# Two cross-attention layers with gated expert feed-forward blocks and layer norm

A Trainium2 kernel in raw Bass, and a series of changes to it. Each change is traced through the code, then its result is given.

The kernel runs two layers over eight batches of 100 tokens. Each layer normalises, projects queries, keys and values, attends with 16 heads, adds the output product, and passes the result through gated experts. Weights and activations are split into fp16 high and low halves, so that a matmul is the sum of three products. The sync queue loads weights and stacks queries and keys, the tensor engine fills `psum`, the scalar engine makes most of the high halves, and the vector engine and gpsimd make the low ones. Much of the working memory lies in one `arena`, and every hand-over between engines is ordered by a counting semaphore such as `w_split`, `proj_ps`, `wf_in` or `fw_split`.

## The inputs

The reference program's inputs, by name, type and shape:

~~~text
x: float32 [8, 100, 512]
ctx_1024: float32 [8, 722, 512]
L0_xattn_w_q: float32 [512, 512]
L0_xattn_w_k: float32 [512, 512]
L0_xattn_w_v: float32 [512, 512]
L0_xattn_w_o: float32 [512, 512]
L0_ffn_gate_w: float32 [8, 512]
L0_ffn_balance_bias: float32 [8]
L0_ffn_w1: float32 [8, 1024, 512]
L0_ffn_w2: float32 [8, 512, 1024]
L1_xattn_Wq: float32 [512, 512]
L1_xattn_bq: float32 [512]
L1_xattn_Wk: float32 [512, 512]
L1_xattn_bk: float32 [512]
L1_xattn_Wv: float32 [512, 512]
L1_xattn_bv: float32 [512]
L1_xattn_Wo: float32 [512, 512]
L1_xattn_bo: float32 [512]
L1_ffn_Wg: float32 [8, 512]
L1_ffn_ln_scale: float32 [8, 512]
L1_ffn_ln_bias: float32 [8, 512]
L1_ffn_W1: float32 [8, 512, 128]
L1_ffn_b1: float32 [8, 128]
L1_ffn_W2: float32 [8, 128, 512]
L1_ffn_b2: float32 [8, 512]
~~~

## The kernel

This version passes the check below. Parts that the changes do not touch are left out, as marked.

~~~python
from contextlib import ExitStack
import concourse.bass as bass
import numpy as np
from concourse import mybir
NB, TQ, D = 8, 100, 512
NT = NB * TQ
NK = 722
NH, DH = 16, 32
NE = 8
HID0 = 1024
HID1 = 128
P = 128
C = D // P
HALF_K = NK // 2
HALF_T = NT // 2
KT_TILES = -(-NK // P)
LAST_K = NK - (KT_TILES - 1) * P
HT = HID0 // P
W_SCALE = 256.0
UNSCALE = 1.0 / W_SCALE
Q_UNSCALE = UNSCALE / float(np.sqrt(DH))
LN_EPS = 1e-5
def key_rows(t):
    return LAST_K if t == KT_TILES - 1 else P
UNITS = [("V", 0), ("K", 0, 0), ("K", 0, 1), ("V", 1), ("K", 1, 0), ("V", 2), ("K", 1, 1),
         ("K", 2, 0), ("V", 3), ("K", 2, 1), ("V", 4), ("K", 3, 0), ("V", 5), ("K", 3, 1)]
NU = len(UNITS)
STEPS = NH + 2
K_UNIT = {(u[1], u[2]): n for n, u in enumerate(UNITS) if u[0] == "K"}
PAIR_LAST = [K_UNIT[(1, 1)], K_UNIT[(3, 1)]]
# ... lines 31 to 40 left out
PASSES_AT = pass_steps()
ENDS_AT = [[u for u, c, k in step if (c, k) == (C - 1, 2)] for step in PASSES_AT]
# ... lines 43 to 45 left out
def build(nc, a):
    fp32, fp16, u32 = mybir.dt.float32, mybir.dt.float16, mybir.dt.uint32
    ALU = mybir.AluOpType
    ACT = mybir.ActivationFunctionType
    AX = mybir.AxisListType
    ctx = ExitStack()
    with ctx:
        def sb(name, shape, dt=fp32):
            return ctx.enter_context(nc.sbuf_tensor(name, shape, dt))
        def sem(name):
            return ctx.enter_context(nc.semaphore(name))
# ... lines 57 to 61 left out
        QT = xTf[:, :, :].rearrange("p c t -> p (c t)").bitcast(fp16).rearrange(
            "p (s c t) -> p s c t", s=2, c=C)
        W = sb("W", [P, 4, 2, C, D], fp16)
# ... lines 65 to 85 left out
        AREA = 28144
        arena = sb("arena", [P, AREA])
        at = [0]
        def part(words, dt=fp32):
            v = arena[:, at[0]:at[0] + words]
            at[0] += words
            return v if dt == fp32 else v.bitcast(dt)
        ctxF = part(C * NK).rearrange("p (c n) -> p c n", c=C)
        ctxH = [part(C * NK, fp16).rearrange("p (s c n) -> p s c n", s=2, c=C) for _ in range(2)]
        KT = part(C * NK, fp16).rearrange("p (s g n) -> p s g n", s=2, g=C)
        kst_at = at[0]
        Kst = part(NH * NK // 2, fp16).rearrange("p (h n) -> p h n", h=NH)
        V = [part(KT_TILES * NH * DH, fp16).rearrange("p (t h s d) -> p t h s d", t=KT_TILES, h=NH, s=2)
# ... lines 99 to 103 left out
        PT = [part(KT_TILES * P, fp16).rearrange("p (s t q) -> p s t q", s=2, t=KT_TILES) for _ in range(2)]
        assert at[0] <= AREA
        def stage_at(words):
            return arena[:, words:words + C * D].rearrange("p (c n) -> p c n", c=C)
# ... lines 108 to 140 left out
        psum = ctx.enter_context(nc.psum_tensor("psum", [P, 8, 512], fp32))
        S_BANK, T_BANK, O_BANK, J_BANK = 0, 2, 4, 6
        hidden_bias = psum[:, O_BANK, NB * NE:NB * NE + NE]
        LOGITS_OUT = (15, 20)
        SPREAD_BANKS = (O_BANK + 1, J_BANK + 1)
# ... lines 146 to 156 left out
        ctx_in, ctx_begun, ctx_hi, ctx_split = sem("ctx_in"), sem("ctx_begun"), sem("ctx_hi"), sem("ctx_split")
        ctx0_hi = sem("ctx0_hi")
        proj_ps, proj_hi, proj_lo = sem("proj_ps"), sem("proj_hi"), sem("proj_lo")
        scores, maxed, probs = sem("scores"), sem("maxed"), sem("probs")
        probsT, pt_hi, pt_lo = sem("probsT"), sem("pt_hi"), sem("pt_lo")
        pv, norm_chain, attn_rows, attn_out = sem("pv"), sem("norm_chain"), sem("attn_rows"), sem("attn_out")
        o_ps, o_add = sem("o_ps"), sem("o_add")
        g_ps, g_pre, g_exp, g_chain, g_done = sem("g_ps"), sem("g_pre"), sem("g_exp"), sem("g_chain"), sem("g_done")
        comb_ps, comb_out = sem("comb_ps"), sem("comb_out")
        wf_in, fw_hi, fw_split = sem("wf_in"), sem("fw_hi"), sem("fw_split")
        h_ps, h_act, h_mul, h_hi, h_lo = sem("h_ps"), sem("h_act"), sem("h_mul"), sem("h_hi"), sem("h_lo")
        y_ps, y_mul, y_add = sem("y_ps"), sem("y_mul"), sem("y_add")
        yt_ps, x_new = sem("yt_ps"), sem("x_new")
        b2_in, b2_hi, b2_split = sem("b2_in"), sem("b2_hi"), sem("b2_split")
        mask_ps, mask_out = sem("mask_ps"), sem("mask_out")
        bh_ps, bh_out, w1m_hi = sem("bh_ps"), sem("bh_out"), sem("w1m_hi")
        out_written = sem("out_written")
        OT_AT = {2 * k: k for k in range(NB - 1)}
        PROD_AT = {2 * k + 2 + i: (k, i) for k in range(NB - 1) for i in range(2)}
        ADD_AT = {2 * k + 4: k for k in range(NB - 1)}
        MOMENTS_AT = {2 * k + 5: k for k in range(NB - 1)}
        APPLY_AT = {2 * k + 6: k for k in range(6)}
        LNT_AT = {2 * k + 7: k for k in range(6)}
        def weight_chunks_at(s, layer, b):
            if b == NB - 2 and 4 <= s < 8:
                return [(layer, 3, s - 4)]
            if b == NB - 2 and layer == 0 and 8 <= s < 12:
                return [(1, 2, s - 8)]
            if b == NB - 1 and layer == 0 and 3 <= s < 11:
                return [(1, (s - 3) // C, (s - 3) % C)]
            return []
        def expert_chunks_at(s, layer, b):
            if layer == 0 and b == NB - 1 and 12 <= s < 16:
                return [s - 12]
            return []
        def expert_blocks_at(s, layer, b):
            if layer == 1 and b == NB - 1 and 3 <= s < 11:
                return [(n // NE, n % NE) for n in range(4 * (s - 3), 4 * (s - 2))]
            return []
        W_ORDER = ((0, 1, 2, 3), (2, 0, 1, 3))
        def w_count(layer, k, c):
            return 16 * layer + 4 * W_ORDER[layer].index(k) + c + 1
        def head(gb, par, h):
            return (gb, par, h) if h >= 0 else (gb - 1, 1 - par, h + NH)
        block = ctx.enter_context(nc.Block())
        @block.sync
        def _(sp):
            def load_weights(layer, k):
                sp.dma_start(Wf[layer][k], a[("wk", "wv", "wq", "wo")[k] + str(layer)]).then_inc(w_in[k], 16)
            def apart():
                sp.wait_ge(x_in, 16)
            def load_ctx(b):
                sp.dma_start(ctxF[:, :, :], a["ctx"][bass.ds(b, 1), :, :, :].rearrange("o p c n -> p (o c) n"))\
                    .then_inc(ctx_in, 16)
            def stack_q(b, par):
                for r in range(3):
                    for j in range(4):
                        src = QT[32 * j:32 * j + 32, r // 2, :, bass.ds(b * TQ, TQ)]
                        sp.dma_start(Qst[par][32 * r:32 * r + 32, j:NH:4, :], src).then_inc(qst_in[par], 16)
            def stack_k(gb, pair):
                sp.wait_ge(proj_lo, gb * NU + PAIR_LAST[pair] + 1)
                for r in range(3):
                    for j in range(4):
                        sp.dma_start(Kst[32 * r:32 * r + 32, 8 * pair + j:8 * pair + 8:4, :],
                                     KT[32 * j:32 * j + 32, r % 2, 2 * pair:2 * pair + 2, :])\
                            .then_inc(kst_in[pair], 16)
            sp.dma_start(ctxF[:, :, :], a["ctx"][0]).then_inc(ctx_in, 16)
            load_weights(0, 0)
# ... lines 225 to 240 left out
            for layer in range(2):
                g0 = layer * NB
                if layer == 1:
                    sp.wait_ge(fw_split, 2 * NE)
                    load_ctx(0)
                sp.wait_ge(ctx_split, g0 + 1)
                load_ctx(1)
                if layer == 1:
                    sp.wait_ge(y_ps, 2 * C * NE)
                    sp.dma_start(boB[0:TQ, :], a["bo"].partition_broadcast(TQ)).then_inc(bo_in, 16)
                stack_k(g0, 0)
                sp.wait_ge(q_lo, 8 * layer + 8)
                stack_q(0, 0)
                stack_k(g0, 1)
                def next_stacks(b, gb, par, between=lambda: None):
                    stack_q(b + 1, 1 - par)
                    stack_k(gb + 1, 0)
                    between()
                    stack_k(gb + 1, 1)
                with sp.Fori(0, 3) as i:
                    for par in range(2):
                        b, gb = 2 * i + par, g0 + 2 * i + par
                        sp.wait_ge(ctx_split, gb + 2)
                        apart()
                        load_ctx(b + 2)
                        next_stacks(b, gb, par)
                sp.wait_ge(ctx_split, g0 + NB)
                load_weights(layer, 3)
                if layer == 0:
                    sp.wait_ge(proj_ps, (NB - 1) * NU)
                    load_weights(1, 2)
                def next_weights():
                    sp.wait_ge(w_split, w_count(layer, 3, 3))
                    if layer == 0:
                        load_weights(1, 0)
                    else:
                        sp.wait_ge(proj_ps, (g0 + NB - 1) * NU)
                        sp.dma_start(wf, a["w1_1"]).then_inc(wf_in, 16)
                next_stacks(NB - 2, g0 + NB - 2, 0, next_weights)
                sp.wait_ge(proj_ps, (g0 + NB) * NU)
                if layer == 0:
                    load_weights(1, 1)
                    sp.wait_ge(w_split, w_count(1, 0, 3))
                    sp.dma_start(wf, a["w1_0"][0]).then_inc(wf_in, 16)
                    sp.wait_ge(fw_split, 1)
                    sp.dma_start(wf, a["w2_0"][0]).then_inc(wf_in, 16)
                    with sp.Fori(1, NE) as e:
                        sp.wait_ge(fw_split, 2 * e)
                        apart()
                        sp.dma_start(wf, a["w1_0"][bass.ds(e, 1), :, :].rearrange("o p n -> p (o n)"))\
                            .then_inc(wf_in, 16)
                        sp.wait_ge(fw_split, 2 * e + 1)
                        apart()
                        sp.dma_start(wf, a["w2_0"][bass.ds(e, 1), :, :].rearrange("o p n -> p (o n)"))\
                            .then_inc(wf_in, 16)
                else:
                    sp.dma_start(b2f[0:NE, :], a["b2"]).then_inc(b2_in, 16)
                    sp.wait_ge(fw_split, 2 * NE + 1)
                    sp.wait_ge(bh_ps, 1)
                    sp.dma_start(wf, a["w2_1"]).then_inc(wf_in, 16)
            for b in range(NB):
                sp.wait_ge(x_new, NB + b + 1)
                sp.dma_start(a["out"][:, b, :], x[0:TQ, b, :]).then_inc(out_written, 16)
            sp.wait_ge(out_written, 16 * NB)
        @block.gpsimd
        def _(pool):
            def split_ctx(gb, par):
                pool.wait_ge(ctx_in, 16 * (gb + 1))
                pool.sem_inc(ctx_begun, 1)
                nc.gpsimd.tensor_copy(ctxH[par][:, 0, :, :], ctxF[:, :, :]).then_inc(ctx_hi, 1)
                pool.wait_ge(ctx_hi, gb)
                nc.gpsimd.tensor_tensor(ctxH[par][:, 1, :, :], ctxF[:, :, :], ctxH[par][:, 0, :, :], ALU.subtract)\
                    .then_inc(ctx_split, 1)
            def norm_root(n, b):
                pool.wait_ge(ln_var, NB * n + b + 1)
                nc.gpsimd.tensor_tensor(rstd[0:TQ, b:b + 1], ve[0:TQ, b:b + 1], mhalf[0:TQ, :], ALU.pow)\
                    .then_inc(ln_rs, 1)
            def norm_roots(n):
                pool.wait_ge(ln_var, NB * n + NB)
                nc.gpsimd.tensor_tensor(rstd[0:TQ, :], ve[0:TQ, :], mhalf[0:TQ, :].broadcast_to([TQ, NB]), ALU.pow)\
                    .then_inc(ln_rs, NB)
            def rescale(weights):
                nc.gpsimd.tensor_scalar(weights, weights, W_SCALE, None, ALU.mult).then_inc(w_scaled, 1)
            def weight_scale(layer, k, c):
                pool.wait_ge(w_in[k], 16 * (layer + 1))
                rescale(Wf[layer][k][:, c, :])
            def w1_scale(k):
                pool.wait_ge(wf_in, 16)
                rescale(wf1[:, k, :])
            def weight_low(layer, k, c):
                pool.wait_ge(w_hi, w_count(layer, k, c))
                nc.gpsimd.tensor_tensor(W[:, k, 1, c, :], Wf[layer][k][:, c, :], W[:, k, 0, c, :], ALU.subtract)\
                    .then_inc(w_split, 1)
            def w1_low(k):
                pool.wait_ge(fw_hi, k + 1)
                ins = nc.gpsimd.tensor_tensor(w1[:, 1, k, :], wf1[:, k, :], w1[:, 0, k, :], ALU.subtract)
                if k == C - 1:
                    ins.then_inc(fw_split, 1)
            pool.wait_ge(const_set, 1)
            for layer in range(2):
                g0 = layer * NB
                if layer == 1:
                    pool.wait_ge(h_ps, 2 * HT * NE)
                    split_ctx(g0, 0)
                norm_roots(2 * layer)
                split_ctx(g0 + 1, 1)
                with pool.Fori(0, 3) as i:
                    for par in range(2):
                        gb = g0 + 2 * i + par
                        pool.wait_ge(proj_ps, (gb + 1) * NU)
                        split_ctx(gb + 2, par)
                for s in range(STEPS):
                    for chunk in weight_chunks_at(s + 1, layer, NB - 1):
                        weight_scale(*chunk)
                    for k in expert_chunks_at(s + 1, layer, NB - 1):
                        w1_scale(k)
                    for chunk in weight_chunks_at(s, layer, NB - 1):
                        weight_low(*chunk)
                    for k in expert_chunks_at(s, layer, NB - 1):
                        w1_low(k)
                    if s in MOMENTS_AT:
                        norm_root(2 * layer + 1, MOMENTS_AT[s])
                norm_root(2 * layer + 1, NB - 1)
        @block.tensor
        def _(pe):
            mm = nc.tensor.matmul
            def bank(k, rows, cols):
                return psum[0:rows, k, 0:cols]
            def rows_transpose(k, b, done):
                for c in range(C):
                    last = nc.tensor.transpose(psum[:, k, c * TQ:(c + 1) * TQ],
                                               tok[0:TQ, b, c * P:(c + 1) * P], ident[0:TQ, 0:TQ])
                last.then_inc(done, 1)
            def three(out, lhs, rhs, first=True, last=True, passes=range(3)):
                n = len(lhs)
                for c in range(n):
                    for k in passes:
                        l_, r_ = lhs[c][k == 2], rhs[c][k == 1]
                        ins = mm(out, l_, r_, start=first and c == 0 and k == 0,
                                 stop=last and c == n - 1 and k == 2)
                return ins
            def xT_of(c, cols):
                return tuple(xT[:, s, c, cols] for s in range(2))
            def queries(layer, us):
                for u in us:
                    g, half = u // 2, u % 2
                    if u == 0:
                        pe.wait_ge(w_split, w_count(layer, 2, 3))
                        pe.wait_ge(ts_lo, NB * 2 * layer + NB)
                    if u >= 2:
# ... lines 391 to 399 left out
            def project(layer, gb, par, u, c, passes=range(3), static_first=False):
                begins = c == 0 and passes[0] == 0
                if begins:
                    if u == 0:
                        pe.wait_ge(ctx_split, gb + 1)
                    if static_first and u < 2:
                        if u == 0:
                            pe.wait_ge(w_split, w_count(layer, 1, 3))
                        if layer == 1:
                            pe.wait_ge(y_mul, 2 * C * NE)
                    else:
                        pe.wait_ge(proj_lo, gb * NU + u - 1)
                k = J_BANK + u % 2
                ends = dict(first=c == 0, last=c == C - 1, passes=passes)
# ... lines 414 to 431 left out
                if c == C - 1 and passes[-1] == 2:
                    ins.then_inc(proj_ps, 1)
            def score(gb, par, h, first):
                if h % 8 == 0:
# ... lines 436 to 452 left out
            def values(gb, par, h):
                if h == 0:
                    pe.wait_ge(proj_lo, (gb + 1) * NU)
                pe.wait_ge(pt_lo, 2 * (gb * NH + h + 1))
                half, k = h // 8, h % 8
# ... lines 458 to 465 left out
            def output_transpose(layer, k):
# ... lines 467 to 470 left out
                elif k == 0:
                    pe.wait_ge(proj_lo, NB * (layer + 1) * NU)
                else:
                    pe.wait_ge(ot_lo, NB * layer + k)
# ... lines 475 to 479 left out
            def output_product(layer, k, half):
                if k == 0 and half == 0:
                    pe.wait_ge(w_split, w_count(layer, 3, 3))
                if half == 0:
                    pe.wait_ge(ot_lo, NB * layer + k + 1)
# ... lines 485 to 563 left out
            def mask_rows():
                pe.wait_ge(bh_out, 1)
                pe.wait_ge(ts_lo, 4 * NB)
                for half in range(2):
                    for k in range(4):
                        last = mm(psum[0:NE, O_BANK + 2 * half, k * TQ:(k + 1) * TQ], g_c[0:TQ, 4 * half + k, :],
                                  ident[0:TQ, 0:TQ], start=True, stop=True)
                    last.then_inc(mask_ps, 1)
            def expert(xe, first, layer, between):
                pe.wait_ge(fw_split, 2 * xe + 1)
                for n in range(2 * HT):
# ... lines 575 to 615 left out
            for layer in range(2):
                g0 = layer * NB
                def units(us):
                    for u in us:
                        for c in range(C):
                            project(layer, g0, 0, u, c, static_first=True)
# ... lines 622 to 645 left out
                def last_rows():
                    output_transpose(layer, NB - 1)
                def last_product():
                    norm_transpose(layer, NB - 2)
                    output_product(layer, NB - 1, 0)
                    output_product(layer, NB - 1, 1)
                    for b in range(4, NB - 1):
                        gate(layer, b)
                def last_norm():
                    norm_transpose(layer, NB - 1)
                def last_gate():
                    gate(layer, NB - 1)
                tail = {("h", 0): [last_rows], ("h", 1): [last_product], ("h", 2): [last_norm], ("h", 3): [last_gate]}
                if layer == 0:
                    expert(0, True, 0, {**tail, ("h", 9): [lambda: spread_gates(0, 0), lambda: spread_gates(0, 1)],
                                        ("h", 15): [lambda: pe.wait_ge(comb_out, 16)]})
                    with pe.Fori(1, NE) as e:
                        expert(e, False, 0, {})
                else:
                    def before_output():
                        pe.wait_ge(comb_out, 32)
                        pe.wait_ge(mask_out, 2)
                        pe.wait_ge(b2_split, 1)
                    expert(NE, True, 1, {
                        **tail, ("h", 3): [last_gate, lambda: spread_gates(1, 0)],
                        ("h", 6): [lambda: spread_gates(1, 1), mask_rows],
                        ("h", 15): [before_output],
                        ("y", 5): [lambda b=b: y_rows(1, b) for b in range(4)],
                        ("y", 7): [lambda b=b: y_rows(1, b) for b in range(4, 8)]})
        @block.scalar
        def _(act):
            copy = ACT.Copy
            def weight_high(layer, k, c, scale=W_SCALE):
                if c == 0:
                    act.wait_ge(w_in[k], 16 * (layer + 1))
                nc.scalar.activation(W[:, k, 0, c, :], Wf[layer][k][:, c, :], copy, scale=scale).then_inc(w_hi, 1)
            def block_high(c, e):
                if c == 0 and e == 0:
                    act.wait_ge(wf_in, 16 * (2 * NE + 1))
                    act.wait_ge(lns_scaled, 1)
                nc.scalar.activation(w1e[:, 0, c, e, :], wfe[:, c, e, :], copy, scale=lnsT[:, c, e:e + 1])\
                    .then_inc(w1m_hi, 1)
            def norm_high(n, b, k, keep):
                act.wait_ge(ts_ps, NB * n + b + 1)
                src = psum[:, k, 0:C * TQ].rearrange("p (c t) -> p c t", c=C)
                if keep:
                    nc.scalar.activation(xTf[:, :, b * TQ:(b + 1) * TQ], src, copy)
                nc.scalar.activation(xT[:, 0, :, b * TQ:(b + 1) * TQ], src, copy).then_inc(ts_hi, 1)
            def output_high(layer, b):
                act.wait_ge(ot_ps, NB * layer + b + 1)
                nc.scalar.activation(xT[:, 0, :, b * TQ:(b + 1) * TQ],
                                     psum[:, J_BANK, 0:C * TQ].rearrange("p (c t) -> p c t", c=C), copy)\
                    .then_inc(ot_hi, 1)
            def queries_high(layer):
                for u in range(2 * C):
                    g, half = u // 2, u % 2
                    act.wait_ge(q_ps, 8 * layer + u + 1)
                    nc.scalar.activation(QT[:, 0, g, half * HALF_T:(half + 1) * HALF_T],
                                         psum[:, O_BANK + u % 2, 0:HALF_T], copy, scale=Q_UNSCALE)\
                        .then_inc(q_hi, 1)
            def unit_high(gb, par, u, very_first=False):
                act.wait_ge(proj_ps, gb * NU + u + 1)
                k = J_BANK + u % 2
                if UNITS[u][0] == "K":
# ... lines 710 to 713 left out
                else:
                    t = UNITS[u][1]
                    r = key_rows(t)
                    out, src = V[par][0:r, t, :, 0, :], psum[0:r, k, :].rearrange("p (h d) -> p h d", h=NH)
                nc.scalar.activation(out, src, copy, scale=UNSCALE).then_inc(proj_hi, 1)
            def probabilities(gb, par, h):
                act.wait_ge(maxed, gb * NH + h + 1)
                nc.scalar.activation(Pr[h % 2][0:TQ, 0:NK].rearrange("q (s n) -> q s n", s=2),
                                     psum[0:TQ, S_BANK:S_BANK + 2, 0:HALF_K], ACT.Exp,
                                     bias=negmax[0:TQ, h % 2:h % 2 + 1],
                                     accum_out=rowsum[0:TQ, par, h:h + 1]).then_inc(probs, 1)
# ... lines 725 to 732 left out
            def attend(layer, b, gb, par, first=False, more=True):
                last_batch = not more
                for s in range(NH if more else STEPS + 1):
# ... lines 736 to 741 left out
                    if last_batch and s - 1 in OT_AT:
                        output_high(layer, OT_AT[s - 1])
                    if last_batch and s - 1 in LNT_AT:
                        norm_high(2 * layer + 1, LNT_AT[s - 1], J_BANK, True)
                    if (s > 0 or not first) and s <= NH:
                        probsT_high(*head(gb, par, s - 1)[::2], first)
                    if s < NH:
                        probabilities(gb, par, s)
                    for lay, k, c in weight_chunks_at(s, layer, b):
                        if last_batch:
                            n = 4 * k + c
                            act.wait_ge(w_scaled, n + 1)
                        weight_high(lay, k, c, 1.0 if last_batch else W_SCALE)
                    for c, e in expert_blocks_at(s, layer, b):
                        block_high(c, e)
                    for k in expert_chunks_at(s, layer, b):
                        if k == 0:
                            act.wait_ge(w_split, w_count(1, 1, 3))
                        act.wait_ge(w_scaled, 2 * C + k + 1)
                        w1_high(0, k, 1.0)
            def piece_high(xe, which, out, src, scale=W_SCALE):
                act.wait_ge(wf_in, 16 * (2 * xe + which + 1))
                nc.scalar.activation(out, src, copy, scale=scale).then_inc(fw_hi, 1)
            def w1_high(xe, k, scale=W_SCALE):
                piece_high(xe, 0, w1[:, 0, k, :], wf1[:, k, :], scale)
            def w2_high(xe, k):
                piece_high(xe, 1, w2[:, 0, 2 * k:2 * k + 2, :],
                           wf[:, 2 * k * D:(2 * k + 2) * D].rearrange("p (j n) -> p j n", j=2))
            def comb_out_of(layer, half):
                for e in range(NE):
                    n = half * NE + e
                    act.wait_ge(comb_ps, 16 * layer + n + 1)
                    nc.scalar.activation(comb[:, e, half * HALF_T:(half + 1) * HALF_T],
                                         psum[:, SPREAD_BANKS[n % 2], 0:HALF_T], copy).then_inc(comb_out, 1)
            def expert0(xe, first):
                if not first:
                    for k in range(C):
                        w1_high(xe, k)
                for n in range(2 * HT):
# ... lines 781 to 786 left out
                    nc.scalar.activation(hc[:, 0, j, half * HALF_T:(half + 1) * HALF_T], src, ACT.Silu,
                                         scale=UNSCALE).then_inc(h_act, 1)
                    if first and n in (0, 2):
                        norm_high(1, NB - 2 + n // 2, J_BANK, True)
# ... lines 791 to 799 left out
            def expert1():
                xe = NE
                def high(n):
                    half, j = n // HT, n % HT
                    act.wait_ge(h_mul, xe * 2 * HT + n + 1 - 2 * HT * NE)
                    nc.scalar.activation(hc[:, 0, j, half * HALF_T:(half + 1) * HALF_T], hp[n % 2], copy)\
                        .then_inc(h_hi, 1)
                def gelu(n):
                    j = n % HT
                    act.wait_ge(h_ps, xe * 2 * HT + n + 1)
                    if n >= 2:
                        act.wait_ge(h_mul, n - 1)
                    nc.scalar.activation(hs[n % 2], psum[:, n % 4, 0:HALF_T], ACT.Gelu, scale=UNSCALE,
                                         bias=biasH[:, j:j + 1]).then_inc(h_act, 1)
# ... lines 814 to 817 left out
                act.wait_ge(b2_in, 16)
                nc.scalar.activation(b2h[0:NE, 0, :], b2f[0:NE, :], copy, scale=W_SCALE).then_inc(b2_hi, 1)
                norm_high(3, NB - 1, J_BANK, True)
                comb_out_of(1, 0)
                high(0)
                for n in range(2, 2 * HT):
                    gelu(n)
                    high(n - 1)
                    if n == 6:
                        comb_out_of(1, 1)
                        for half in range(2):
                            act.wait_ge(mask_ps, half + 1)
                            nc.scalar.activation(maskT[0:NE, half * HALF_T:(half + 1) * HALF_T],
                                                 psum[0:NE, O_BANK + 2 * half, 0:HALF_T], copy).then_inc(mask_out, 1)
                    if n >= 8 and n % 2 == 0:
                        w2_high(xe, n // 2 - 4)
                high(2 * HT - 1)
            for layer in range(2):
                g0 = layer * NB
                def units(us):
                    for u in us:
                        unit_high(g0, 0, u, very_first=layer == 0)
                if layer == 0:
                    act.wait_ge(ctx_in, 16)
                    for c in range(C):
                        nc.scalar.activation(ctxH[0][:, 0, c, :], ctxF[:, c, :], copy).then_inc(ctx0_hi, 1)
                    for k in (0, 1):
                        for c in range(C):
                            weight_high(0, k, c)
                    act.wait_ge(w_split, w_count(0, 1, 3))
                units(range(0, 6))
                if layer == 0:
                    act.wait_ge(ident_in, 16)
                    nc.scalar.activation(ident16[:, :], ident[:, :], copy).then_inc(id16_set, 1)
                    for c in range(C):
                        weight_high(0, 2, c)
# ... lines 854 to 874 left out
        def _(dve):
            v = nc.vector
            def low(out, src, scale, high):
                return v.scalar_tensor_tensor(out, src, scale, high, ALU.mult, ALU.subtract)
            def weight_low(layer, k, c):
                dve.wait_ge(w_hi, w_count(layer, k, c))
                low(W[:, k, 1, c, :], Wf[layer][k][:, c, :], W_SCALE, W[:, k, 0, c, :]).then_inc(w_split, 1)
            def block_low(c, e):
                dve.wait_ge(w1m_hi, NE * c + e + 1)
                ins = low(w1e[:, 1, c, e, :], wfe[:, c, e, :], lnsT[:, c, e:e + 1], w1e[:, 0, c, e, :])
                if c == C - 1 and e == NE - 1:
                    ins.then_inc(fw_split, 1)
            def norm_stats(n, b):
                v.bn_stats(bst[0:TQ, b, :], x[0:TQ, b, :]).then_inc(ln_st, 1)
            def norm_moments(n, b):
                dve.wait_ge(ln_st, NB * n + b + 1)
                v.bn_aggr(mv[0:TQ, b, :], bst[0:TQ, b, :]).then_inc(ln_ag, 1)
            def norm_variance(n, b):
                dve.wait_ge(ln_ag, NB * n + b + 1)
                v.tensor_scalar(ve[0:TQ, b:b + 1], mv[0:TQ, b, 1:2], LN_EPS, None, ALU.add).then_inc(ln_var, 1)
            def norm_variances(n):
                dve.wait_ge(ln_ag, NB * n + NB)
                v.tensor_scalar(ve[0:TQ, :], mv[0:TQ, :, 1], LN_EPS, None, ALU.add).then_inc(ln_var, NB)
            def norm_apply(n, b):
                dve.wait_ge(ln_rs, NB * n + b + 1)
                v.tensor_scalar(tok[0:TQ, b, :], x[0:TQ, b, :], mv[0:TQ, b, 0:1], rstd[0:TQ, b:b + 1],
                                ALU.subtract, ALU.mult).then_inc(ln_out, 1)
            def norm_low(n, b, k):
                dve.wait_ge(ts_hi, NB * n + b + 1)
                cols = slice(b * TQ, (b + 1) * TQ)
                low(xT[:, 1, :, cols], psum[:, k, 0:C * TQ].rearrange("p (c t) -> p c t", c=C), 1.0,
                    xT[:, 0, :, cols]).then_inc(ts_lo, 1)
            def output_low(layer, b):
                dve.wait_ge(ot_hi, NB * layer + b + 1)
                cols = slice(b * TQ, (b + 1) * TQ)
                low(xT[:, 1, :, cols], psum[:, J_BANK, 0:C * TQ].rearrange("p (c t) -> p c t", c=C), 1.0,
                    xT[:, 0, :, cols]).then_inc(ot_lo, 1)
            def output_add(layer, b):
                dve.wait_ge(o_ps, NB * layer + b + 1)
                if layer == 1:
                    dve.wait_ge(bo_add, NB)
                v.scalar_tensor_tensor(x[0:TQ, b, :], psum[0:TQ, J_BANK + 1, :], UNSCALE, x[0:TQ, b, :],
                                       ALU.mult, ALU.add).then_inc(o_add, 1)
            def output_stats(layer, b):
                dve.wait_ge(o_add, NB * layer + b + 1)
                norm_stats(2 * layer + 1, b)
            def queries_low(layer):
                for u in range(2 * C):
                    g, half = u // 2, u % 2
                    dve.wait_ge(q_hi, 8 * layer + u + 1)
                    cols = slice(half * HALF_T, (half + 1) * HALF_T)
                    low(QT[:, 1, g, cols], psum[:, O_BANK + u % 2, 0:HALF_T], Q_UNSCALE, QT[:, 0, g, cols])\
                        .then_inc(q_lo, 1)
            def unit_low(gb, par, u):
                dve.wait_ge(proj_hi, gb * NU + u + 1)
                k = J_BANK + u % 2
                if UNITS[u][0] == "K":
# ... lines 932 to 939 left out
            def row_max(gb, h):
                dve.wait_ge(scores, gb * NH + h + 1)
                v.tensor_reduce(negmax[0:TQ, h % 2:h % 2 + 1], psum[0:TQ, S_BANK:S_BANK + 2, 0:HALF_K], AX.XY, ALU.max,
                                negate=True).then_inc(maxed, 1)
            def probsT_low(gb, h):
                for k in range(2):
                    dve.wait_ge(pt_hi, 2 * (gb * NH + h) + k + 1)
                    low(PT[h % 2][:, 1, 3 * k:3 * k + 3, 0:TQ],
                        psum[:, T_BANK + k, 0:3 * TQ].rearrange("p (t q) -> p t q", t=3), 1.0,
                        PT[h % 2][:, 0, 3 * k:3 * k + 3, 0:TQ]).then_inc(pt_lo, 1)
            def normalise(layer, b, gb, par, half):
# ... lines 951 to 953 left out
                v.tensor_reduce(red[0:TQ, :, :], psum[0:TQ, O_BANK + half, :].rearrange("q (h s d) -> q h d s", h=8, s=2),
                                AX.X, ALU.add).then_inc(norm_chain, 1)
                dve.wait_ge(norm_chain, 2 * n + 2)
                w = D // 2
# ... lines 958 to 960 left out
            def value_bias(b, gb):
                dve.wait_ge(attn_rows, 2 * gb + 2)
                rows = tok[0:TQ, bass.ds(b, 1), :].rearrange("q o d -> q (o d)")
                v.tensor_tensor(rows, rows, bvB[0:TQ, :], ALU.add).then_inc(attn_out, 1)
            def finish_rows(layer, b, gb, par):
                normalise(layer, b, gb, par, 1)
                if layer == 1:
                    value_bias(b, gb)
            def attend(layer, b, gb, par, first=False, more=True, split_out=False):
# ... lines 970 to 1005 left out
                if last_batch:
                    finish_rows(layer, b, gb, par)
            def find_top(n, src, bs=range(NB)):
                for b in bs:
                    last = v.max(g_m[0:TQ, b, :], src[0:TQ, b, :])
# ... lines 1011 to 1022 left out
            def route_two():
                dve.wait_ge(g_exp, 1)
                v.tensor_scalar(g_1[0:TQ, :, :], g_e[0:TQ, :, :], 1.0, None, ALU.add).then_inc(g_chain, 1)
                dve.wait_ge(g_chain, 1)
                v.reciprocal(g_s[0:TQ, :, :], g_1[0:TQ, :, :]).then_inc(g_chain, 1)
# ... lines 1028 to 1048 left out
            def logits_out(half):
                rows = slice(4 * half, 4 * half + 4)
                dve.wait_ge(g_ps, 2 + half)
                v.tensor_copy(g_s[0:TQ, rows, :], logits[:, rows, :]).then_inc(g_chain, 1)
# ... lines 1053 to 1062 left out
            def y_scale(xe, u):
                half, m = u // C, u % C
                dve.wait_ge(y_add, xe * 2 * C + u + 1)
                dve.wait_ge(y_ps, xe * 2 * C + u + 1)
                gates = comb[:, bass.ds(xe, 1), half * HALF_T:(half + 1) * HALF_T].rearrange("p o t -> p (o t)")
                v.scalar_tensor_tensor(ytmp[u % 2], psum[:, 4 + u % 4, 0:HALF_T], UNSCALE, gates, ALU.mult, ALU.mult)\
                    .then_inc(y_mul, 1)
            def y_sum(xe, u):
                half, m = u // C, u % C
                cols = slice(half * HALF_T, (half + 1) * HALF_T)
                dve.wait_ge(y_mul, xe * 2 * C + u + 1)
                v.tensor_tensor(yT[:, m, cols], yT[:, m, cols], ytmp[u % 2], ALU.add).then_inc(y_add, 1)
            def y_pieces(xe, us):
                for u in us:
                    y_scale(xe, u)
                    if u % 2 == 1:
                        y_sum(xe, u - 1)
                        y_sum(xe, u)
            def w1_low(xe, k):
                dve.wait_ge(fw_hi, 8 * xe + k + 1)
                ins = low(w1[:, 1, k, :], wf1[:, k, :], W_SCALE, w1[:, 0, k, :])
                if k == C - 1:
                    ins.then_inc(fw_split, 1)
            def w2_low(xe, k, done):
                dve.wait_ge(fw_hi, done)
                ins = low(w2[:, 1, 2 * k:2 * k + 2, :].rearrange("p j n -> p (j n)"),
                          wf[:, 2 * k * D:(2 * k + 2) * D], W_SCALE,
                          w2[:, 0, 2 * k:2 * k + 2, :].rearrange("p j n -> p (j n)"))
                if k == C - 1:
                    ins.then_inc(fw_split, 1)
            def last_rows(layer):
                output_add(layer, NB - 1)
                output_stats(layer, NB - 1)
                norm_moments(2 * layer + 1, NB - 1)
                norm_variance(2 * layer + 1, NB - 1)
                norm_apply(2 * layer + 1, NB - 1)
# ... lines 1099 to 1124 left out
            def expert1():
                def low_half(n):
                    half, j = n // HT, n % HT
                    cols = slice(half * HALF_T, (half + 1) * HALF_T)
                    dve.wait_ge(h_hi, n + 1)
                    v.tensor_tensor(hc[:, 1, j, cols], hp[n % 2], hc[:, 0, j, cols], ALU.subtract).then_inc(h_lo, 1)
                dve.wait_ge(bh_ps, 1)
                v.tensor_tensor(biasH[:, :], hidden_bias, b1T[:, :], ALU.add).then_inc(bh_out, 1)
                logits_out(0)
                norm_low(3, NB - 2, J_BANK)
# ... lines 1135 to 1137 left out
                dve.wait_ge(b2_hi, 1)
                low(b2h[0:NE, 1, :], b2f[0:NE, :], W_SCALE, b2h[0:NE, 0, :]).then_inc(b2_split, 1)
                for n in range(2 * HT):
                    half, j = n // HT, n % HT
# ... lines 1142 to 1156 left out
            def x_update(layer, b):
                dve.wait_ge(yt_ps, NB * layer + b + 1)
                v.tensor_tensor(x[0:TQ, b, :], psum[0:TQ, T_BANK + b % 2, :], x[0:TQ, b, :], ALU.add)\
                    .then_inc(x_new, 1)
# ... lines 1161 to 1163 left out
            def query_biases():
                dve.wait_ge(bias_in, 64)
                dve.wait_ge(bias_split, 1)
                v.tensor_scalar(padB[0:1, :, :], biasF[0:1, :, :], W_SCALE, None, ALU.mult)
                v.tensor_scalar(biasHi[32:33, :, :], biasF[32:33, :, :], W_SCALE, None, ALU.mult).then_inc(bias_split, 1)
                dve.wait_ge(bias_split, 2)
                low(padB[32:33, :, :], biasF[32:33, :, :], W_SCALE, biasHi[32:33, :, :]).then_inc(bias_split, 1)
                dve.wait_ge(bias_split, 3)
            for layer in range(2):
                g0 = layer * NB
                n0 = 2 * layer
                def unit(u):
                    unit_low(g0, 0, u)
# ... lines 1177 to 1192 left out
                    unit(1)
                    for b in range(NB):
                        x_update(0, b)
                    for b in range(NB):
                        dve.wait_ge(x_new, b + 1)
                        norm_stats(2, b)
                for b in range(NB):
                    norm_moments(n0, b)
                unit(2)
                norm_variances(n0)
                unit(3)
                for b in range(NB):
                    norm_apply(n0, b)
                unit(4)
                unit(5)
                if layer == 0:
                    for c in range(C):
                        weight_low(0, 2, c)
                for b in range(NB):
# ... lines 1212 to 1215 left out
                if layer == 0:
                    dve.wait_ge(small_in, 16 * 8)
                    v.tensor_scalar(lnsT[:, :, :], lnsT[:, :, :], W_SCALE, None, ALU.mult).then_inc(lns_scaled, 1)
                else:
                    dve.wait_ge(bo_in, 16)
                    for b in range(NB):
                        v.tensor_tensor(x[0:TQ, b, :], x[0:TQ, b, :], boB[0:TQ, :], ALU.add).then_inc(bo_add, 1)
                for k in range(2):
                    v.memset(Pr[k][0:TQ, NK:KT_TILES * P], 0.0)
# ... lines 1225 to 1242 left out
                else:
                    expert1()
                    for us, bs in ((range(0, 6), range(0, 4)), (range(6, 8), range(4, 8))):
                        for u in us:
                            half, m = u // C, u % C
                            dve.wait_ge(y_ps, 2 * C * NE + u + 1)
                            v.tensor_scalar(yT[:, m, half * HALF_T:(half + 1) * HALF_T], psum[:, 4 + u % 4, 0:HALF_T],
                                            UNSCALE, None, ALU.mult).then_inc(y_mul, 1)
                        for b in bs:
                            x_update(1, b)
def kernel(x, ctx_1024, L0_xattn_w_q, L0_xattn_w_k, L0_xattn_w_v, L0_xattn_w_o, L0_ffn_gate_w,
# ... lines 1254 to 1258 left out
    def chunks(w):
        w = np.asarray(w)
        return w.reshape(-1, P, w.shape[-1]).transpose(1, 0, 2)
# ... lines 1262 to 1284 left out
    for name, value in arrays.items():
        value = np.ascontiguousarray(value)
        feeds[f"in_{name}"] = value
        a[name] = nc.dram_tensor(f"in_{name}", value.shape, mybir.dt.from_np(value.dtype), kind="ExternalInput").ap()
    a["out"] = nc.dram_tensor("out_rows", (TQ, NB, D), mybir.dt.float32, kind="ExternalOutput").ap()
# ... lines 1290 to 1293 left out
~~~

## The check

Each version is built for the chip and then run in the instruction-level simulator with its race detector on. The run must end, and the outputs must be finite and agree with the reference within bounds. A version can fail by a data race (a PSUM bank conflict among them), a semaphore race, a deadlock, NaN or inf, wrong values, a read of memory that it has not written, or a refusal by the build. The simulator fills memory that was never written with NaN and refuses most reads of bytes that still belong to an earlier tile.

## Change 1, to the kernel above

~~~diff
--- before.py
+++ after.py
@@ -269,16 +269,11 @@
                 if layer == 0:
                     sp.wait_ge(proj_ps, (NB - 1) * NU)
                     load_weights(1, 2)
-                def next_weights():
-                    sp.wait_ge(w_split, w_count(layer, 3, 3))
-                    if layer == 0:
-                        load_weights(1, 0)
-                    else:
-                        sp.wait_ge(proj_ps, (g0 + NB - 1) * NU)
-                        sp.dma_start(wf, a["w1_1"]).then_inc(wf_in, 16)
-                next_stacks(NB - 2, g0 + NB - 2, 0, next_weights)
+                next_stacks(NB - 2, g0 + NB - 2, 0)
                 sp.wait_ge(proj_ps, (g0 + NB) * NU)
+                sp.wait_ge(w_split, w_count(layer, 3, 3))
                 if layer == 0:
+                    load_weights(1, 0)
                     load_weights(1, 1)
                     sp.wait_ge(w_split, w_count(1, 0, 3))
                     sp.dma_start(wf, a["w1_0"][0]).then_inc(wf_in, 16)
~~~

The change removes `next_weights` from `sync`, calls `next_stacks` without it, and issues `load_weights(1, 0)` after the waits on `proj_ps` and `w_split` that follow the last stacks. Two things are to be checked: whether `Wf[1][0]` is loaded before `weight_scale` and `weight_high` use it, and whether `w1_1` reaches `wf` and `wf_in` reaches `16 * (2 * NE + 1)` for `block_high`.

`weight_chunks_at` hands out chunks of `k` 0 and 1 for layer 0 and batch `NB - 1` from `s` 3 on. `weight_scale`, and `weight_high` at `c == 0`, stand behind `w_in[k]` at `16 * (layer + 1)`, which is 32 for `Wf[1][0]`. `load_weights(0, 0)` gives 16 and the moved `load_weights(1, 0)` gives the other 16, so both readers still follow the load.

`wf_in` rises by 16 per load of `wf`. Layer 0 makes two loads for expert 0 and two in each of the seven trips of `sp.Fori(1, NE)`: 16 loads, 256. `block_high` awaits `16 * (2 * NE + 1)`, 272. The load of `a["w1_1"]` stood in the deleted `next_weights`, and the `else` branch of `sync` loads only `b2` and, behind `sp.wait_ge(fw_split, 2 * NE + 1)`, `a["w2_1"]`.

`fw_split` ends layer 0 at 16. The seventeenth increment is in `block_low`, which waits for `w1m_hi`, and only `block_high` raises that. So `sync` waits on the vector engine, the vector engine on the scalar engine, and the scalar engine on a load that `sync` never issues. The counts stay at 16, 0 and 256.

Verdict: it deadlocks.

Result: the version deadlocked.

~~~text
DeadlockException: Deadlock detected!
simulate(): machine quiescent with 29 timeline(s) still parked — deadlock:
  core 0 I-13841: parked on SemWait { wait: SyncWait { sync_type: semaphore, id: 163, ant_name: Some("wf_in"), wait_mode: sem_ge_imm, wait_value: Some(272), wait_reg: None }, receive_overhead_ns: 4 }
  core 0 I-17145: parked on SemWait { wait: SyncWait { sync_type: semaphore, id: 183, ant_name: Some("w1m_hi"), wait_mode: sem_ge_imm, wait_value: Some(1), wait_reg: None }, receive_overhead_ns: 7 }
  core 0 I-17147: parked on DeviceAcquire { device: Engine { engine: DVE, component: WAIT_STAGE }, role: OTHER, parts: DeviceParts { mask: 65535, mode: 0 } }
  core 0 I-17149: parked on DeviceAcquire { device: Engine { engine: DVE, component: WAIT_STAGE }, role: OTHER, parts: DeviceParts { mask: 65535, mode: 0 } }
[cut]
~~~

## Change 2, to the kernel above

~~~diff
--- before.py
+++ after.py
@@ -892,9 +892,6 @@
             def norm_variance(n, b):
                 dve.wait_ge(ln_ag, NB * n + b + 1)
                 v.tensor_scalar(ve[0:TQ, b:b + 1], mv[0:TQ, b, 1:2], LN_EPS, None, ALU.add).then_inc(ln_var, 1)
-            def norm_variances(n):
-                dve.wait_ge(ln_ag, NB * n + NB)
-                v.tensor_scalar(ve[0:TQ, :], mv[0:TQ, :, 1], LN_EPS, None, ALU.add).then_inc(ln_var, NB)
             def norm_apply(n, b):
                 dve.wait_ge(ln_rs, NB * n + b + 1)
                 v.tensor_scalar(tok[0:TQ, b, :], x[0:TQ, b, :], mv[0:TQ, b, 0:1], rstd[0:TQ, b:b + 1],
@@ -1199,7 +1196,8 @@
                 for b in range(NB):
                     norm_moments(n0, b)
                 unit(2)
-                norm_variances(n0)
+                for b in range(NB):
+                    norm_variance(n0, b)
                 unit(3)
                 for b in range(NB):
                     norm_apply(n0, b)
~~~

The change drops `norm_variances` and has the vector engine call `norm_variance` once per batch between `unit(2)` and `unit(3)`. Two things are to be checked: whether the increments of `ln_var` add up to the `NB * n + NB` that `norm_roots` awaits, and whether each column of `ve` is written only after `ln_ag` covers the `mv` entry it reads.

Each `norm_variance` ends in `.then_inc(ln_var, 1)`, and the new loop calls it 8 times, so one round adds 8. `norm_roots(2 * layer)` awaits `NB * n + NB`: 8 for `n` 0 and 24 for `n` 2. Between them the round of `n` 1 takes the count from 8 to 16, and `norm_root(1, b)` waits for 9 to 16. Gpsimd therefore reads the whole of `ve` only after the eighth column's increment.

`norm_moments(n0, b)` writes `mv[0:TQ, b, :]` and raises `ln_ag` by 1, in batch order, ahead of `unit(2)`. `norm_variance(n0, b)` awaits `NB * n + b + 1` and reads only `mv[0:TQ, b, 1:2]`. The page "PSUM — Partial Sum Buffer" of the Trainium skill states that the VectorE queue is strict FIFO, so that count includes the increment of batch `b`.

The columns are disjoint. For layer 1, the earlier reads of `ve` by `norm_root(1, b)` are finished, because layer 0's `last_rows` holds the vector queue in `norm_apply(1, NB - 1)` until `ln_rs` is 16.

Verdict: it passes the check.

Result: the version passed the check.

## Change 3, on top of change 2

~~~diff
--- before.py
+++ after.py
@@ -315,24 +315,12 @@
                 pool.wait_ge(ln_var, NB * n + b + 1)
                 nc.gpsimd.tensor_tensor(rstd[0:TQ, b:b + 1], ve[0:TQ, b:b + 1], mhalf[0:TQ, :], ALU.pow)\
                     .then_inc(ln_rs, 1)
-            def norm_roots(n):
-                pool.wait_ge(ln_var, NB * n + NB)
-                nc.gpsimd.tensor_tensor(rstd[0:TQ, :], ve[0:TQ, :], mhalf[0:TQ, :].broadcast_to([TQ, NB]), ALU.pow)\
-                    .then_inc(ln_rs, NB)
-            def rescale(weights):
-                nc.gpsimd.tensor_scalar(weights, weights, W_SCALE, None, ALU.mult).then_inc(w_scaled, 1)
-            def weight_scale(layer, k, c):
-                pool.wait_ge(w_in[k], 16 * (layer + 1))
-                rescale(Wf[layer][k][:, c, :])
-            def w1_scale(k):
-                pool.wait_ge(wf_in, 16)
-                rescale(wf1[:, k, :])
-            def weight_low(layer, k, c):
-                pool.wait_ge(w_hi, w_count(layer, k, c))
+            def weight_low(n, layer, k, c):
+                pool.wait_ge(w_scaled, n + 1)
                 nc.gpsimd.tensor_tensor(W[:, k, 1, c, :], Wf[layer][k][:, c, :], W[:, k, 0, c, :], ALU.subtract)\
                     .then_inc(w_split, 1)
             def w1_low(k):
-                pool.wait_ge(fw_hi, k + 1)
+                pool.wait_ge(w_scaled, 2 * C + k + 1)
                 ins = nc.gpsimd.tensor_tensor(w1[:, 1, k, :], wf1[:, k, :], w1[:, 0, k, :], ALU.subtract)
                 if k == C - 1:
                     ins.then_inc(fw_split, 1)
@@ -342,20 +330,19 @@
                 if layer == 1:
                     pool.wait_ge(h_ps, 2 * HT * NE)
                     split_ctx(g0, 0)
-                norm_roots(2 * layer)
+                for b in range(NB):
+                    norm_root(2 * layer, b)
                 split_ctx(g0 + 1, 1)
                 with pool.Fori(0, 3) as i:
                     for par in range(2):
                         gb = g0 + 2 * i + par
                         pool.wait_ge(proj_ps, (gb + 1) * NU)
                         split_ctx(gb + 2, par)
+                n = 0
                 for s in range(STEPS):
-                    for chunk in weight_chunks_at(s + 1, layer, NB - 1):
-                        weight_scale(*chunk)
-                    for k in expert_chunks_at(s + 1, layer, NB - 1):
-                        w1_scale(k)
                     for chunk in weight_chunks_at(s, layer, NB - 1):
-                        weight_low(*chunk)
+                        weight_low(n, *chunk)
+                        n += 1
                     for k in expert_chunks_at(s, layer, NB - 1):
                         w1_low(k)
                     if s in MOMENTS_AT:
@@ -675,10 +662,12 @@
         @block.scalar
         def _(act):
             copy = ACT.Copy
-            def weight_high(layer, k, c, scale=W_SCALE):
+            def weight_high(layer, k, c):
                 if c == 0:
                     act.wait_ge(w_in[k], 16 * (layer + 1))
-                nc.scalar.activation(W[:, k, 0, c, :], Wf[layer][k][:, c, :], copy, scale=scale).then_inc(w_hi, 1)
+                nc.scalar.activation(W[:, k, 0, c, :], Wf[layer][k][:, c, :], copy, scale=W_SCALE).then_inc(w_hi, 1)
+            def rescale(weights):
+                nc.scalar.activation(weights, weights, copy, scale=W_SCALE).then_inc(w_scaled, 1)
             def block_high(c, e):
                 if c == 0 and e == 0:
                     act.wait_ge(wf_in, 16 * (2 * NE + 1))
@@ -748,24 +737,25 @@
                     if s < NH:
                         probabilities(gb, par, s)
                     for lay, k, c in weight_chunks_at(s, layer, b):
+                        weight_high(lay, k, c)
                         if last_batch:
-                            n = 4 * k + c
-                            act.wait_ge(w_scaled, n + 1)
-                        weight_high(lay, k, c, 1.0 if last_batch else W_SCALE)
+                            act.wait_ge(w_hi, w_count(lay, k, c))
+                            rescale(Wf[lay][k][:, c, :])
                     for c, e in expert_blocks_at(s, layer, b):
                         block_high(c, e)
                     for k in expert_chunks_at(s, layer, b):
                         if k == 0:
                             act.wait_ge(w_split, w_count(1, 1, 3))
-                        act.wait_ge(w_scaled, 2 * C + k + 1)
-                        w1_high(0, k, 1.0)
-            def piece_high(xe, which, out, src, scale=W_SCALE):
+                        w1_high(0, k)
+                        act.wait_ge(fw_hi, k + 1)
+                        rescale(wf1[:, k, :])
+            def piece_high(xe, which, k, out, src):
                 act.wait_ge(wf_in, 16 * (2 * xe + which + 1))
-                nc.scalar.activation(out, src, copy, scale=scale).then_inc(fw_hi, 1)
-            def w1_high(xe, k, scale=W_SCALE):
-                piece_high(xe, 0, w1[:, 0, k, :], wf1[:, k, :], scale)
+                nc.scalar.activation(out, src, copy, scale=W_SCALE).then_inc(fw_hi, 1)
+            def w1_high(xe, k):
+                piece_high(xe, 0, k, w1[:, 0, k, :], wf1[:, k, :])
             def w2_high(xe, k):
-                piece_high(xe, 1, w2[:, 0, 2 * k:2 * k + 2, :],
+                piece_high(xe, 1, k, w2[:, 0, 2 * k:2 * k + 2, :],
                            wf[:, 2 * k * D:(2 * k + 2) * D].rearrange("p (j n) -> p j n", j=2))
             def comb_out_of(layer, half):
                 for e in range(NE):
~~~

The change moves the in-place scaling of `Wf` and `wf1` from gpsimd to the scalar engine, after the high halves, and replaces `norm_roots` with per-batch `norm_root` calls. Two things are to be checked: whether each `w_scaled` count that gpsimd awaits covers the chunk it subtracts, and whether each `rescale` starts only after the high-half copy has finished reading the same words.

`rescale` on the scalar engine raises `w_scaled` by 1. In layer 0's last batch it runs at `s` 3 to 10 for eight chunks of `Wf`, then at `s` 12 to 15 for four chunks of `wf1`. The page "TensorE: Matmul & The Clock Gate" of the Trainium skill calls ACT a strict FIFO, so counts 1 to 8 belong to `Wf` chunks in order and 9 to 12 to `wf1`. Gpsimd's `n` walks the same eight chunks awaiting `n + 1`, and `w1_low(k)` awaits `2 * C + k + 1`, 9 to 12. Layer 1 has no such chunks, so resetting `n` is harmless.

Each `rescale` follows a wait on its own high copy. `w_count(1, 0, c)` is 21 to 24 and `w_count(1, 1, c)` is 25 to 28, the positions of those copies in `W_ORDER`. For `wf1`, `fw_hi` at `k + 1` counts the first four `w1_high` copies. The copy has thus read the unscaled words before they change, and gpsimd subtracts a finished high half from scaled words.

The eight `norm_root` calls raise `ln_rs` by 1 each, matching `norm_apply`'s `NB * n + b + 1`.

Verdict: it passes the check.

Result: the version passed the check.

## Change 4, on top of change 3

~~~diff
--- before.py
+++ after.py
@@ -248,15 +248,14 @@
                 if layer == 1:
                     sp.wait_ge(y_ps, 2 * C * NE)
                     sp.dma_start(boB[0:TQ, :], a["bo"].partition_broadcast(TQ)).then_inc(bo_in, 16)
-                stack_k(g0, 0)
                 sp.wait_ge(q_lo, 8 * layer + 8)
                 stack_q(0, 0)
+                stack_k(g0, 0)
                 stack_k(g0, 1)
-                def next_stacks(b, gb, par, between=lambda: None):
+                def next_stacks(b, gb, par):
                     stack_q(b + 1, 1 - par)
-                    stack_k(gb + 1, 0)
-                    between()
-                    stack_k(gb + 1, 1)
+                    for pair in range(2):
+                        stack_k(gb + 1, pair)
                 with sp.Fori(0, 3) as i:
                     for par in range(2):
                         b, gb = 2 * i + par, g0 + 2 * i + par
@@ -269,16 +268,11 @@
                 if layer == 0:
                     sp.wait_ge(proj_ps, (NB - 1) * NU)
                     load_weights(1, 2)
-                def next_weights():
-                    sp.wait_ge(w_split, w_count(layer, 3, 3))
-                    if layer == 0:
-                        load_weights(1, 0)
-                    else:
-                        sp.wait_ge(proj_ps, (g0 + NB - 1) * NU)
-                        sp.dma_start(wf, a["w1_1"]).then_inc(wf_in, 16)
-                next_stacks(NB - 2, g0 + NB - 2, 0, next_weights)
+                next_stacks(NB - 2, g0 + NB - 2, 0)
                 sp.wait_ge(proj_ps, (g0 + NB) * NU)
+                sp.wait_ge(w_split, w_count(layer, 3, 3))
                 if layer == 0:
+                    load_weights(1, 0)
                     load_weights(1, 1)
                     sp.wait_ge(w_split, w_count(1, 0, 3))
                     sp.dma_start(wf, a["w1_0"][0]).then_inc(wf_in, 16)
@@ -294,6 +288,7 @@
                         sp.dma_start(wf, a["w2_0"][bass.ds(e, 1), :, :].rearrange("o p n -> p (o n)"))\
                             .then_inc(wf_in, 16)
                 else:
+                    sp.dma_start(wf, a["w1_1"]).then_inc(wf_in, 16)
                     sp.dma_start(b2f[0:NE, :], a["b2"]).then_inc(b2_in, 16)
                     sp.wait_ge(fw_split, 2 * NE + 1)
                     sp.wait_ge(bh_ps, 1)
~~~

The change issues the first `stack_q` before `stack_k`, drops the `between` hook, and moves the loads of `Wf[1][0]` and `w1_1` after the last stacks. Two things are to be checked: whether the later `w1_1` load still brings `wf_in` to the count `block_high` awaits, and whether every wait `sync` now passes before those loads can be met without the loaded data.

Layer 0 loads `wf` 2 + 7 * 2 = 16 times, which puts `wf_in` at 256. `sp.dma_start(wf, a["w1_1"])` now heads the `else` branch, ahead of `sp.wait_ge(fw_split, 2 * NE + 1)`, and adds 16. That makes 272, the `16 * (2 * NE + 1)` that `block_high` awaits, and the load does not stand behind the increment that `block_low` makes.

Before the moved loads `sync` waits for `proj_ps` at 112 or 224 and `w_split` at `w_count(layer, 3, 3)`, 16 or 32. The latter counts `wo` chunks placed in batch 6 at `s` 4 to 7, and `load_weights(layer, 3)` precedes them on `sync`.

The loaded data is first wanted in batch 7 at `s` 3. The scalar queue passes `output_high(layer, 0)` at `s` 1, whose transpose stands behind `pe.wait_ge(proj_lo, NB * (layer + 1) * NU)`, 112 or 224. `unit_low` follows `unit_high`, which follows `proj_ps`, so every projection is over by then. The earlier `q_lo` wait needs no `Kst`, since a score needs `Qst` from `stack_q` as well.

Verdict: it passes the check.

Result: the version passed the check.

## Change 5, on top of change 3

~~~diff
--- before.py
+++ after.py
@@ -248,15 +248,14 @@
                 if layer == 1:
                     sp.wait_ge(y_ps, 2 * C * NE)
                     sp.dma_start(boB[0:TQ, :], a["bo"].partition_broadcast(TQ)).then_inc(bo_in, 16)
-                stack_k(g0, 0)
                 sp.wait_ge(q_lo, 8 * layer + 8)
                 stack_q(0, 0)
+                stack_k(g0, 0)
                 stack_k(g0, 1)
-                def next_stacks(b, gb, par, between=lambda: None):
+                def next_stacks(b, gb, par):
                     stack_q(b + 1, 1 - par)
-                    stack_k(gb + 1, 0)
-                    between()
-                    stack_k(gb + 1, 1)
+                    for pair in range(2):
+                        stack_k(gb + 1, pair)
                 with sp.Fori(0, 3) as i:
                     for par in range(2):
                         b, gb = 2 * i + par, g0 + 2 * i + par
@@ -269,16 +268,11 @@
                 if layer == 0:
                     sp.wait_ge(proj_ps, (NB - 1) * NU)
                     load_weights(1, 2)
-                def next_weights():
-                    sp.wait_ge(w_split, w_count(layer, 3, 3))
-                    if layer == 0:
-                        load_weights(1, 0)
-                    else:
-                        sp.wait_ge(proj_ps, (g0 + NB - 1) * NU)
-                        sp.dma_start(wf, a["w1_1"]).then_inc(wf_in, 16)
-                next_stacks(NB - 2, g0 + NB - 2, 0, next_weights)
+                next_stacks(NB - 2, g0 + NB - 2, 0)
                 sp.wait_ge(proj_ps, (g0 + NB) * NU)
+                sp.wait_ge(w_split, w_count(layer, 3, 3))
                 if layer == 0:
+                    load_weights(1, 0)
                     load_weights(1, 1)
                     sp.wait_ge(w_split, w_count(1, 0, 3))
                     sp.dma_start(wf, a["w1_0"][0]).then_inc(wf_in, 16)
@@ -294,6 +288,7 @@
                         sp.dma_start(wf, a["w2_0"][bass.ds(e, 1), :, :].rearrange("o p n -> p (o n)"))\
                             .then_inc(wf_in, 16)
                 else:
+                    sp.dma_start(wf, a["w1_1"]).then_inc(wf_in, 16)
                     sp.dma_start(b2f[0:NE, :], a["b2"]).then_inc(b2_in, 16)
                     sp.wait_ge(fw_split, 2 * NE + 1)
                     sp.wait_ge(bh_ps, 1)
@@ -882,6 +877,9 @@
             def norm_variance(n, b):
                 dve.wait_ge(ln_ag, NB * n + b + 1)
                 v.tensor_scalar(ve[0:TQ, b:b + 1], mv[0:TQ, b, 1:2], LN_EPS, None, ALU.add).then_inc(ln_var, 1)
+            def norm_variances(n):
+                dve.wait_ge(ln_ag, NB * n + NB)
+                v.tensor_scalar(ve[0:TQ, :], mv[0:TQ, :, 1], LN_EPS, None, ALU.add).then_inc(ln_var, NB)
             def norm_apply(n, b):
                 dve.wait_ge(ln_rs, NB * n + b + 1)
                 v.tensor_scalar(tok[0:TQ, b, :], x[0:TQ, b, :], mv[0:TQ, b, 0:1], rstd[0:TQ, b:b + 1],
@@ -1186,8 +1184,7 @@
                 for b in range(NB):
                     norm_moments(n0, b)
                 unit(2)
-                for b in range(NB):
-                    norm_variance(n0, b)
+                norm_variances(n0)
                 unit(3)
                 for b in range(NB):
                     norm_apply(n0, b)
~~~

The change reorders the first stacks, moves the loads of `Wf[1][0]` and `w1_1` after the last stacks, and restores `norm_variances` on the vector engine. Two things are to be checked: whether the single `ln_var` increment of `NB` satisfies each per-batch wait in `norm_root` with `ve` complete, and whether `wf` is free when `w1_1` lands and loaded before `block_high` reads it.

`norm_variances(n0)` awaits `ln_ag` at `NB * n + NB`, so all eight `mv` entries exist, and one instruction writes the whole of `ve` and adds 8 to `ln_var` on completion. `norm_root(2 * layer, b)` awaits `NB * n + b + 1`: 1 to 8 in layer 0, 17 to 24 in layer 1. The count stands at 0 and at 16 before that instruction, the round of `n` 1 having added 8 singly. No wait passes early, and all eight pass together on a complete `ve`.

`sync` in the version it starts from loaded `w1_1` after `w_split` 32 and `proj_ps` 15 * 14 = 210. Now it does so after `w_split` 32 and `proj_ps` 224, so whatever those counts cleared in `wf` is clear. Layer 0's use of `wf` ended at `fw_split` 16, awaited earlier on the same queue.

The load takes `wf_in` from 256 to 272, which `block_high` awaits. Scalar reaches `block_high` at `s` 3 of batch 7, after `output_high(1, 0)`, whose transpose follows `proj_lo` at 224; hence `proj_ps` 224 comes without `w1_1`.

Verdict: it passes the check.

Result: the version passed the check.

## Change 6, on top of change 3

~~~diff
--- before.py
+++ after.py
@@ -248,15 +248,14 @@
                 if layer == 1:
                     sp.wait_ge(y_ps, 2 * C * NE)
                     sp.dma_start(boB[0:TQ, :], a["bo"].partition_broadcast(TQ)).then_inc(bo_in, 16)
-                stack_k(g0, 0)
                 sp.wait_ge(q_lo, 8 * layer + 8)
                 stack_q(0, 0)
+                stack_k(g0, 0)
                 stack_k(g0, 1)
-                def next_stacks(b, gb, par, between=lambda: None):
+                def next_stacks(b, gb, par):
                     stack_q(b + 1, 1 - par)
-                    stack_k(gb + 1, 0)
-                    between()
-                    stack_k(gb + 1, 1)
+                    for pair in range(2):
+                        stack_k(gb + 1, pair)
                 with sp.Fori(0, 3) as i:
                     for par in range(2):
                         b, gb = 2 * i + par, g0 + 2 * i + par
@@ -269,16 +268,11 @@
                 if layer == 0:
                     sp.wait_ge(proj_ps, (NB - 1) * NU)
                     load_weights(1, 2)
-                def next_weights():
-                    sp.wait_ge(w_split, w_count(layer, 3, 3))
-                    if layer == 0:
-                        load_weights(1, 0)
-                    else:
-                        sp.wait_ge(proj_ps, (g0 + NB - 1) * NU)
-                        sp.dma_start(wf, a["w1_1"]).then_inc(wf_in, 16)
-                next_stacks(NB - 2, g0 + NB - 2, 0, next_weights)
+                next_stacks(NB - 2, g0 + NB - 2, 0)
                 sp.wait_ge(proj_ps, (g0 + NB) * NU)
+                sp.wait_ge(w_split, w_count(layer, 3, 3))
                 if layer == 0:
+                    load_weights(1, 0)
                     load_weights(1, 1)
                     sp.wait_ge(w_split, w_count(1, 0, 3))
                     sp.dma_start(wf, a["w1_0"][0]).then_inc(wf_in, 16)
@@ -294,6 +288,7 @@
                         sp.dma_start(wf, a["w2_0"][bass.ds(e, 1), :, :].rearrange("o p n -> p (o n)"))\
                             .then_inc(wf_in, 16)
                 else:
+                    sp.dma_start(wf, a["w1_1"]).then_inc(wf_in, 16)
                     sp.dma_start(b2f[0:NE, :], a["b2"]).then_inc(b2_in, 16)
                     sp.wait_ge(fw_split, 2 * NE + 1)
                     sp.wait_ge(bh_ps, 1)
@@ -746,16 +741,15 @@
                     for k in expert_chunks_at(s, layer, b):
                         if k == 0:
                             act.wait_ge(w_split, w_count(1, 1, 3))
-                        w1_high(0, k)
-                        act.wait_ge(fw_hi, k + 1)
-                        rescale(wf1[:, k, :])
-            def piece_high(xe, which, k, out, src):
+                        act.wait_ge(w_scaled, 2 * C + k + 1)
+                        w1_high(0, k, 1.0)
+            def piece_high(xe, which, out, src, scale=W_SCALE):
                 act.wait_ge(wf_in, 16 * (2 * xe + which + 1))
-                nc.scalar.activation(out, src, copy, scale=W_SCALE).then_inc(fw_hi, 1)
-            def w1_high(xe, k):
-                piece_high(xe, 0, k, w1[:, 0, k, :], wf1[:, k, :])
+                nc.scalar.activation(out, src, copy, scale=scale).then_inc(fw_hi, 1)
+            def w1_high(xe, k, scale=W_SCALE):
+                piece_high(xe, 0, w1[:, 0, k, :], wf1[:, k, :], scale)
             def w2_high(xe, k):
-                piece_high(xe, 1, k, w2[:, 0, 2 * k:2 * k + 2, :],
+                piece_high(xe, 1, w2[:, 0, 2 * k:2 * k + 2, :],
                            wf[:, 2 * k * D:(2 * k + 2) * D].rearrange("p (j n) -> p j n", j=2))
             def comb_out_of(layer, half):
                 for e in range(NE):
~~~

The change reorders stacks, moves two weight loads later, and makes the scalar engine await `w_scaled` and copy `wf1` at scale 1.0 without its own `rescale`. Two things are to be checked: whether the moved `w1_1` load precedes every read of it by `block_high`, and whether some engine scales `wf1` and raises `w_scaled` to `2 * C + k + 1` before `w1_high` runs.

`sp.dma_start(wf, a["w1_1"])` heads the layer-1 `else` branch and takes `wf_in` from 256, after layer 0's 16 loads, to the 272 that `block_high` awaits. That count is right, but it concerns layer 1, and the second place lies in layer 0.

`w_scaled` is raised only by `rescale` on the scalar engine; gpsimd has no scaling left in the version it starts from. With `rescale(wf1[:, k, :])` deleted, the remaining calls are those on `Wf[lay][k][:, c, :]` at `s` 3 to 10 of layer 0's last batch: eight, so the count ends at 8. At `s` 12 with `k` 0 the scalar queue reaches `act.wait_ge(w_scaled, 2 * C + k + 1)`, which is 9. Only this queue could raise the count, and nothing ahead of the wait takes it past 8.

Gpsimd stops in `w1_low(0)` on the same 9, so `fw_split` stays at 0 and `sync` never passes `sp.wait_ge(fw_split, 1)`. `output_high(0, 6)`, due at `s` 13, never runs, so the vector engine stops in `output_low` at `ot_hi` 7 and the tensor engine in `norm_transpose` at `ot_lo` 7.

Verdict: it deadlocks.

Result: the version deadlocked.

~~~text
DeadlockException: Deadlock detected!
simulate(): machine quiescent with 25 timeline(s) still parked — deadlock:
  core 0 I-12402: parked on SemWait { wait: SyncWait { sync_type: semaphore, id: 117, ant_name: Some("w_scaled"), wait_mode: sem_ge_imm, wait_value: Some(9), wait_reg: None }, receive_overhead_ns: 4 }
  core 0 I-15529: parked on SemWait { wait: SyncWait { sync_type: semaphore, id: 127, ant_name: Some("ot_hi"), wait_mode: sem_ge_imm, wait_value: Some(7), wait_reg: None }, receive_overhead_ns: 7 }
  core 0 I-15531: parked on DeviceAcquire { device: Engine { engine: DVE, component: WAIT_STAGE }, role: OTHER, parts: DeviceParts { mask: 65535, mode: 0 } }
  core 0 I-15533: parked on DeviceAcquire { device: Engine { engine: DVE, component: WAIT_STAGE }, role: OTHER, parts: DeviceParts { mask: 65535, mode: 0 } }
[cut]
~~~
